# A change to a kernel

A Trainium2 kernel in Tile for eight cores. Each change is traced through the code before it is run; then its result is given, and at the end why.

## The inputs

From the reference program:

~~~python
kernel_name = 'mk_xattn_ffn_d1_seqx_r4_9c85bd'
~~~

The reference program's inputs, by name, type and shape, before any split over the cores:

~~~text
x: bfloat16 [8, 512, 256]
ctx_1024: bfloat16 [8, 512, 256]
L0_xattn_Wq: bfloat16 [256, 256]
L0_xattn_Wkv: bfloat16 [256, 512]
L0_xattn_Wo: bfloat16 [256, 256]
L0_xattn_rel_bias: bfloat16 [32, 16]
L0_ffn_gate_weight: bfloat16 [32, 256]
L0_ffn_e_score_correction_bias: bfloat16 [32]
L0_ffn_experts_gate_up: bfloat16 [32, 256, 256]
L0_ffn_experts_down: bfloat16 [32, 256, 128]
L0_ffn_shared_gate_w: bfloat16 [256, 256]
L0_ffn_shared_up_w: bfloat16 [256, 256]
L0_ffn_shared_down_w: bfloat16 [256, 256]
~~~

## The kernel

This version passes the check below.

~~~python
import numpy as np
import ml_dtypes
from contextlib import ExitStack
from concourse import bass, mybir
from concourse.libnrt import PhysicalAddress, get_dma_mask_from_physical, logical_to_physical_core_id
BF = mybir.dt.bfloat16
F16 = mybir.dt.float16
F32 = mybir.dt.float32
ALU = mybir.AluOpType
ACT = mybir.ActivationFunctionType
AX = mybir.AxisListType
ENG = mybir.EngineType
NH, D, E, NE = 16, 16, 256, 32
NPB = 3
def input_shard_spec():
    ax = ("core_a", "core_b", "hbm")
    return {"x": (ax, None, None), "ctx_1024": (ax, None, None)}
def _bucket(rel):
    rel = np.asarray(rel)
    b = (rel > 0).astype(np.int64) * 16
    a = np.abs(rel)
    af = np.maximum(a, 1).astype(np.float32)
    large = 8 + (np.log(af / np.float32(8)).astype(np.float32) / np.float32(np.log(16.0)) * np.float32(8)).astype(np.int32)
    large = np.minimum(large, 15)
    return b + np.where(a < 8, a, large)
def _const_bucket():
    c = np.zeros((32, 512), np.float32)
    i = np.arange(511)
    c[_bucket(255 - i), i] = 1.0
    return c.astype(ml_dtypes.bfloat16)
def _const_flip():
    return np.eye(128, dtype=np.float32)[::-1].astype(ml_dtypes.bfloat16)
def _const_ident():
    return np.eye(128, dtype=np.float32).astype(np.float16)
def _const_mask():
    p = np.arange(128)
    return ((p[:, None] % 64) // 16 == np.arange(4)[None]).astype(np.float32)
def _const_sel():
    c = np.zeros((32, 8, 128), np.float32)
    for e in range(8):
        c[e, e] = 1.0
    return c.reshape(32, 1024).astype(ml_dtypes.bfloat16)
def kernel(tc, ins, outs):
    nc = tc.nc
    x_d, ctx_d, out_d = ins["x"], ins["ctx_1024"], outs[0]
    wq_d, wkv_d, wo_d, rb_d = ins["L0_xattn_Wq"], ins["L0_xattn_Wkv"], ins["L0_xattn_Wo"], ins["L0_xattn_rel_bias"]
    gate_d, gb_d = ins["L0_ffn_gate_weight"], ins["L0_ffn_e_score_correction_bias"]
    egu_d, ed_d = ins["L0_ffn_experts_gate_up"], ins["L0_ffn_experts_down"]
    sg_d, su_d, sd_d = ins["L0_ffn_shared_gate_w"], ins["L0_ffn_shared_up_w"], ins["L0_ffn_shared_down_w"]
    cb_d = nc.inline_tensor(_const_bucket(), name="c_bucket")
    cf_d = nc.inline_tensor(_const_flip(), name="c_flip")
    ci_d = nc.inline_tensor(_const_ident(), name="c_ident")
    cs_d = nc.inline_tensor(_const_sel(), name="c_sel")
    cm_d = nc.inline_tensor(_const_mask(), name="c_mask")
    with ExitStack() as st:
        cp = st.enter_context(tc.sbuf_pool(name="cp", bufs=1))
        dp = st.enter_context(tc.tile_pool(name="dp", bufs=1, space=bass.MemoryType.DRAM))
        wk = st.enter_context(tc.sbuf_pool(name="wk", bufs=3))
        psm = st.enter_context(tc.psum_pool(name="psm", bufs=1))
        pso = st.enter_context(tc.psum_pool(name="pso", bufs=2))
        pp = st.enter_context(tc.sbuf_pool(name="pp", bufs=8))
        hp = st.enter_context(tc.sbuf_pool(name="hp", bufs=4))
        zz = cp.tile([128, 512], BF, name="zz")
        nc.vector.memset(zz[:], 0.0)
        xt = cp.tile([128, 4, E], BF, name="xt")
        ctx = cp.tile([128, 4, E], BF, name="ctx")
        xv = x_d[:].rearrange("b (t p) h -> p (b t) h", p=128)
        cb = cp.tile([32, 512], BF, name="cb")
        rb = cp.tile([32, 16], BF, name="rb")
        flip = cp.tile([128, 128], BF, name="flip")
        ident = cp.tile([128, 128], F16, name="ident")
        msk = cp.tile([128, 4], F32, name="msk")
        wkv = cp.tile([128, 2, 512], BF, name="wkv")
        wq = cp.tile([128, 2, 256], BF, name="wq")
        wo = cp.tile([128, 2, 256], BF, name="wo")
        selE = cp.tile([32, 8, 128], BF, name="selE")
        gbB = cp.tile([128, 32], BF, name="gbB")
        bfar = cp.tile([128, 2, 2, 4], BF, name="bfar")
        nc.vector.memset(bfar[:], 0.0)
        nh = cp.tile([128, 2], F32, name="nh")
        nc.vector.memset(nh[:], -0.5)
        one1 = cp.tile([128, 128], BF, name="one1")
        nc.vector.memset(one1[:], 1.0)
        onesS = cp.tile([128, 2, 32], BF, name="onesS")
        va = cp.tile([128, 4, 2, 2, 4, 32], F16, name="va")
        for s in range(2):
            nc.vector.memset(onesS[:, s, 16 * s:16 * s + 16], 1.0)
            nc.vector.memset(onesS[:, s, 16 - 16 * s:32 - 16 * s], 0.0)
            nc.vector.memset(va[:, :, :, s, :, 16 - 16 * s:32 - 16 * s], 0.0)
        gT = cp.tile([128, 2, 32], BF, name="gT")
        sgT = cp.tile([128, 2, 256], BF, name="sgT")
        suT = cp.tile([128, 2, 256], BF, name="suT")
        sdT = cp.tile([128, 2, 256], BF, name="sdT")
        wgu = [cp.tile([128, 2, 1024], BF, name=f"wgu{i}") for i in range(8)]
        wd = [cp.tile([128, 1, 1024], BF, name=f"wd{i}") for i in range(8)]
        every = [cp.tile([128, 8, 2, E], BF, name=f"every{h}") for h in range(2)]
        ctxT = cp.tile([128, 2, 512], BF, name="ctxT")
        kr = [cp.tile([128, 512], F16, name=f"kr{c}") for c in range(2)]
        kT = [cp.tile([128, 4, 512], F16, name=f"kT{c}") for c in range(2)]
        qT = [cp.tile([128, 2, 256], F16, name=f"qT{h}") for h in range(2)]
        T = [cp.tile([128, 4, 384], BF, name=f"T{i}") for i in range(4)]
        ew = cp.tile([16, 512], BF, name="ew")
        attnT = [[cp.tile([128, 256], F16, name=f"attnT{h}{c}") for c in range(2)] for h in range(2)]
        xhT = [cp.tile([128, 2, 256], F16, name=f"xhT{h}") for h in range(2)]
        xlT = [cp.tile([128, 2, 256], F16, name=f"xlT{h}") for h in range(2)]
        cB = [cp.tile([128, 32, 256], BF, name=f"cB{h}") for h in range(2)]
        res = [cp.tile([128, 2, E], BF, name=f"res{h}") for h in range(2)]
        def stats(srcs):
            mv = wk.tile([128, 2, 2], F32, name="mv")
            s6s = []
            for i, s in enumerate(srcs):
                s6 = wk.tile([128, 6], F32, name="s6")
                nc.vector.bn_stats(s6[:], s)
                s6s.append(s6)
            for i in range(2):
                nc.vector.bn_aggr(mv[:, i, :], s6s[i][:])
            va_ = wk.tile([128, 2], F32, name="va_")
            nc.vector.tensor_scalar(va_[:], mv[:, :, 1], 1e-5, None, ALU.add)
            rs = wk.tile([128, 2], F32, name="rs")
            nc.gpsimd.tensor_tensor(rs[:], va_[:], nh[:], ALU.pow)
            return mv, rs
        ms = tc.manual_schedule(engines={ENG.PE, ENG.Activation, ENG.DVE, ENG.Pool, ENG.SP})
        ms.__enter__()
        nc.sync.dma_start(out=xt[:, 0:2, :], in_=xv[:, 0:2, :])
        nc.scalar.dma_start(out=ctx[:], in_=ctx_d[:].rearrange("b (t p) h -> p (b t) h", p=128))
        nc.gpsimd.dma_start(out=rb[:], in_=rb_d[:])
        nc.sync.dma_start(out=flip[:], in_=cf_d[:])
        nc.scalar.dma_start(out=wkv[:], in_=wkv_d[:].rearrange("(c p) n -> p c n", p=128))
        nc.gpsimd.dma_start(out=cb[:], in_=cb_d[:])
        nc.scalar.preload_act_table_set("natural_log_exp_and_others")
        nc.sync.dma_start(out=ident[:], in_=ci_d[:])
        nc.sync.dma_start(out=wq[:], in_=wq_d[:].rearrange("(c p) n -> p c n", p=128))
        nc.sync.dma_start(out=msk[:], in_=cm_d[:])
        for side, row in ((0, 15), (1, 31)):
            nc.gpsimd.dma_start(out=bfar[0:128:64, side, :, :], in_=rb_d[row:row + 1, :].rearrange("o (c r a) -> (o r) c a", c=2, r=2))
        nc.sync.dma_start(out=xt[:, 2:4, :], in_=xv[:, 2:4, :])
        nc.sync.dma_start_transpose(out=gT[:], in_=gate_d[:])
        nc.sync.dma_start_transpose(out=sgT[:], in_=sg_d[:])
        nc.sync.dma_start_transpose(out=suT[:], in_=su_d[:])
        def mt(shape, dt):
            return psm.tile(shape, dt, name="mt")
        xns = {}
        def xstats(h):
            xs = [xt[:, 2 * h + i, :] for i in range(2)]
            xns[h] = (xs,) + stats(xs)
        def xnorm(h):
            xs, mv, rs = xns[h]
            xn = wk.tile([128, 2, E], F16, name="xn")
            for i in range(2):
                nc.vector.tensor_scalar(xn[:, i, :], xs[i], mv[:, i, 0:1], rs[:, i:i + 1], ALU.subtract, ALU.mult)
            xns[h] = xn
        def xtrans(h):
            xn = xns[h]
            xnT = wk.tile([128, 2, 256], F16, name="xnT")
            tp = mt([128, 2, 256], F16)
            for c in range(2):
                for i in range(2):
                    nc.tensor.transpose(tp[:, c, 128 * i:128 * i + 128], xn[:, i, 128 * c:128 * c + 128], ident[:])
            nc.vector.tensor_copy(xnT[:], tp[:])
            xns[h] = xnT
        def qproj(h):
            xnT = xns[h]
            qp = mt([128, 2, 256], F32)
            for c in range(2):
                for cc in range(2):
                    nc.tensor.matmul(qp[:, c, :], wq[:, cc, 128 * c:128 * c + 128], xnT[:, cc, :],
                                     start=(c == 0 and cc == 0), stop=(cc == 1), skip_group_check=True)
            for c in range(2):
                nc.vector.tensor_copy(qT[h][:, c], qp[:, c])
        def kproj(c, kp):
            for cc in range(2):
                nc.tensor.matmul(kp[:], wkv[:, cc, 128 * c:128 * c + 128], ctxT[:, cc, :], start=(cc == 0), stop=(cc == 1))
        def kmask(c, a):
            nc.gpsimd.tensor_tensor(kT[c][:, a, :], kr[c][:], msk[:, a:a + 1].broadcast_to([128, 512]), ALU.mult)
        def vproj(kb, vp):
            for c in range(2):
                nc.tensor.matmul(vp[:], ctxT[:, c, 128 * kb:128 * kb + 128], wkv[:, c, 256:512], start=(c == 0), stop=(c == 1))
            return vp
        def vevac(kb, vp):
            vv = vp[:].rearrange("p (c m s d) -> p c m s d", c=2, m=4, s=2)
            nc.vector.tensor_copy(va[:, kb, :, 0, :, 0:16], vv[:, :, :, 0, :])
            nc.vector.tensor_copy(va[:, kb, :, 1, :, 16:32], vv[:, :, :, 1, :])
        with tc.psum_pool(name="ps0", bufs=2) as ps0:
            jk = mt([128, 512], F32)
            def warm(n):
                for _ in range(n):
                    nc.tensor.matmul(jk[:], zz[:, 0:128], zz[:], start=True, stop=True, skip_group_check=True)
            warm(7)
            xstats(0)
            rbp = cp.tile([32, 2, 2, 2, 2], BF, name="rbp")
            for c in range(2):
                nc.vector.tensor_copy(rbp[:, c], rb[:, 8 * c:8 * c + 8].rearrange("b (r a s) -> b s a r", r=2, a=2))
            kps = [ps0.tile([128, 512], F32, name="kp") for _ in range(2)]
            for c in range(2):
                tp = ps0.tile([128, 512], BF, name="tp")
                for t in range(4):
                    nc.tensor.transpose(tp[:, 128 * t:128 * t + 128], ctx[:, t, 128 * c:128 * c + 128], flip[:])
                nc.scalar.copy(ctxT[:, c, :], tp[:])
            xnorm(0)
            wps, kp0 = kps
            nc.tensor.matmul(wps[0:16, :], rbp[:].rearrange("b c s a r -> b (c s a r)"), cb[:], start=True, stop=True)
            nc.scalar.activation(ew[:], wps[0:16, :], ACT.Exp)
            wscr = dp.tile([16, 512], BF, name="wscr")
            nc.scalar.dma_start(out=wscr[:], in_=ew[:])
            base = wscr[:]
            for i in range(4):
                src = bass.AP(base.tensor, base.offset + 4 * i * 512, [[1, 128], [512, 4], [1, 384]])
                nc.sync.dma_start(out=T[i][:], in_=src)
            nc.sync.dma_start(out=wo[:], in_=wo_d[:].rearrange("(c p) n -> p c n", p=128))
            nc.sync.dma_start(out=selE[:], in_=cs_d[:].rearrange("k (e p) -> k e p", e=8))
            nc.sync.dma_start(out=gbB[:], in_=gb_d[:].unsqueeze(0).broadcast_to([128, 32]))
            nc.sync.dma_start_transpose(out=sdT[:], in_=sd_d[:])
            for i in range(8):
                nc.sync.dma_start_transpose(out=wgu[i][:], in_=egu_d[4 * i:4 * i + 4].rearrange("e i h -> (e i) h"))
                nc.sync.dma_start_transpose(out=wd[i][:], in_=ed_d[4 * i:4 * i + 4].rearrange("e h i -> (e h) i"))
            xtrans(0)
            kproj(0, kp0)
            nc.scalar.mul(kT[0][:, 0, :], kp0[:], msk[:, 0:1])
            nc.scalar.mul(kT[0][:, 2, :], kp0[:], msk[:, 2:3])
            qproj(0)
            vps = [vproj(kb, ps0.tile([128, 256], F32, name="tp")) for kb in range(2)]
            nc.vector.tensor_copy(kr[0][:], kp0[:])
            for kb in range(2):
                vevac(kb, vps[kb])
            kmask(0, 1)
            kmask(0, 3)
        def prep():
            vevac(2, vproj(2, mt([128, 256], F32)))
            yield
            vevac(3, vproj(3, mt([128, 256], F32)))
            yield
            kp = mt([128, 512], F32)
            kproj(1, kp)
            nc.vector.tensor_copy(kr[1][:], kp[:])
            kmask(1, 0)
            yield
            xstats(1)
            yield
            kmask(1, 2)
            xnorm(1)
            yield
            xtrans(1)
            yield
            kmask(1, 1)
            qproj(1)
            yield
            yield
            kmask(1, 3)
            yield
        acc, cTs = {}, {}
        def chain(h):
            yield
            acc[h] = psm.tile([128, 2, 256], F32, name="accA") if h == 0 else pso.tile([128, 2, 256], F32, name="os")
            x2 = acc[h]
            for i in range(2):
                nc.tensor.matmul(x2[:, i, :], ident[:], xt[:, 2 * h + i, :], start=(i == 0), stop=False, skip_group_check=True)
                for c in range(2):
                    nc.tensor.matmul(x2[:, i, :], attnT[h][c][:, 128 * i:128 * i + 128], wo[:, c, :], start=False, stop=(c == 1),
                                     skip_group_check=True)
            mv, rs = stats([x2[:, i, :] for i in range(2)])
            yield
            xf, xh, xl = [], [], []
            for i in range(2):
                f = wk.tile([128, E], F32, name="xf")
                nc.vector.tensor_scalar(f[:], x2[:, i, :], mv[:, i, 0:1], rs[:, i:i + 1], ALU.subtract, ALU.mult)
                hi = wk.tile([128, E], F16, name="xh")
                nc.gpsimd.tensor_copy(hi[:], f[:])
                xf.append(f)
                xh.append(hi)
            for i in range(2):
                lo = wk.tile([128, E], F16, name="xl")
                nc.gpsimd.tensor_tensor(lo[:], xf[i][:], xh[i][:], ALU.subtract)
                xl.append(lo)
            yield
            yield
            tp = mt([128, 2, 256], F16)
            for i in range(2):
                for c in range(2):
                    nc.tensor.transpose(tp[:, c, 128 * i:128 * i + 128], xh[i][:, 128 * c:128 * c + 128], ident[:])
            nc.vector.tensor_copy(xhT[h][:], tp[:])
            yield
            tp = mt([128, 2, 256], F16)
            for i in range(2):
                for c in range(2):
                    nc.tensor.transpose(tp[:, c, 128 * i:128 * i + 128], xl[i][:, 128 * c:128 * c + 128], ident[:])
            nc.vector.tensor_copy(xlT[h][:], tp[:])
            yield
            lp = mt([128, 2, 32], F32)
            k = 0
            for i in range(2):
                for src in (xhT[h], xlT[h]):
                    for c in range(2):
                        nc.tensor.matmul(lp[:, i, :], src[:, c, 128 * i:128 * i + 128], gT[:, c, :], start=(k == 0), stop=(k == 7),
                                         skip_group_check=True)
                        k += 1
            sc = wk.tile([128, 2, 32], F32, name="sc")
            if h == 0:
                nc.scalar.activation(sc[:], lp[:], ACT.Exp, scale=-1.0)
                yield
                nc.vector.tensor_scalar(sc[:], sc[:], 1.0, None, ALU.add)
                nc.vector.reciprocal(sc[:], sc[:])
            else:
                nc.scalar.activation(sc[:], lp[:], ACT.Tanh, scale=0.5)
                yield
                nc.vector.tensor_scalar(sc[:], sc[:], 0.5, 0.5, ALU.mult, ALU.add)
            sfc = wk.tile([128, 2, 32], F32, name="sfc")
            nc.vector.tensor_tensor(sfc[:], sc[:], gbB[:].unsqueeze(1).broadcast_to([128, 2, 32]), ALU.add)
            yield
            gm = wk.tile([128, 2, 8], F32, name="gm")
            nc.vector.tensor_reduce(gm[:], sfc[:].rearrange("p t (g e) -> p t g e", e=4), AX.X, ALU.max)
            m8 = wk.tile([128, 2, 8], F32, name="m8")
            gr = wk.tile([128, 2, 8], F32, name="gr")
            for t in range(2):
                nc.vector.max(m8[:, t, :], gm[:, t, :])
            nc.vector.memset(m8[:, :, 4:8], 3.0e38)
            for t in range(2):
                nc.vector.match_replace(gr[:, t, :], m8[:, t, :], gm[:, t, :], -3.0e38)
            nc.vector.tensor_tensor(gr[:], gr[:], gm[:], ALU.not_equal)
            mk = wk.tile([128, 2, 32], F32, name="mk")
            nc.vector.tensor_tensor(mk[:].rearrange("p t (g e) -> p (t g) e", e=4),
                                    sfc[:].rearrange("p t (g e) -> p (t g) e", e=4),
                                    gr[:].rearrange("p t g -> p (t g)").unsqueeze(2).broadcast_to([128, 16, 4]), ALU.mult)
            yield
            t8 = wk.tile([128, 2, 8], F32, name="t8")
            mr = wk.tile([128, 2, 32], F32, name="mr")
            for t in range(2):
                nc.vector.max(t8[:, t, :], mk[:, t, :])
            nc.vector.memset(t8[:, :, 6:8], 3.0e38)
            for t in range(2):
                nc.vector.match_replace(mr[:, t, :], t8[:, t, :], mk[:, t, :], -3.0e38)
            nc.vector.tensor_tensor(mr[:], mr[:], mk[:], ALU.not_equal)
            nc.vector.tensor_tensor(sc[:], sc[:], mr[:], ALU.mult)
            dn = wk.tile([128, 2], F32, name="dn")
            nc.vector.tensor_reduce(dn[:], sc[:], AX.X, ALU.add)
            nc.vector.tensor_scalar(dn[:], dn[:], 1e-20, None, ALU.add)
            nc.vector.reciprocal(dn[:], dn[:])
            cw = wk.tile([128, 2, 32], F16, name="cw")
            nc.vector.scalar_tensor_tensor(cw[:], sc[:], 2.5, dn[:].unsqueeze(2).broadcast_to([128, 2, 32]), ALU.mult, ALU.mult)
            yield
            cps = mt([32, 256], F16)
            for t in range(2):
                nc.tensor.transpose(cps[:, 128 * t:128 * t + 128], cw[:, t, :], ident[:])
            cT = cp.tile([32, 256], BF, name=f"cT{h}")
            nc.vector.tensor_copy(cT[:], cps[:])
            cTs[h] = cT
            cd = dp.tile([32, 256], BF, name=f"cscr{h}")
            nc.sync.dma_start(out=cd[:], in_=cT[:])
            for lo, hi in ((0, 4), (4, 8), (8, 16), (16, 32)):
                nc.sync.dma_start(out=cB[h][:, lo:hi, :],
                                  in_=cd[lo:hi, :].rearrange("e t -> (e t)").unsqueeze(0).broadcast_to([128, 256 * (hi - lo)]))
            yield
        def step(g):
            if g is not None:
                next(g, None)
        pss_cm = tc.psum_pool(name="pss", bufs=2, reuse_waits="tile")
        pss = pss_cm.__enter__()
        pairs = [(h, c, s, kp) for h in range(2) for c in range(2) for s in range(2) for kp in range(2)]
        def scores(pr, gens, tms, both=False):
            h, c, s, kp = pr
            Ps = []
            new = []
            for a_ in range(2):
                a = s + 2 * a_
                sps = pss.tile([128, 2, 2, 256], F32, name="sps")
                far = []
                for b in range(2):
                    kb = 2 * kp + b
                    for r in range(2):
                        nc.tensor.matmul(sps[:, r, b, :], kT[c][64 * r:64 * r + 64, a, 128 * kb:128 * kb + 128],
                                         qT[h][64 * r:64 * r + 64, c, :], start=(b == 0), stop=False,
                                         tile_position=(64 * r, 0), skip_group_check=True)
                    fq = [q for q in range(2) if abs(kb - (2 * h + q)) >= 2]
                    if fq:
                        far.append((b, 128 * fq[0], 128 * fq[-1] + 128))
                for b, lo, hi in far:
                    for r in range(2):
                        nc.tensor.matmul(sps[:, r, b, lo:hi], one1[64 * r:64 * r + 64, 0:128],
                                         bfar[64 * r:64 * r + 64, kp, c, a:a + 1].broadcast_to([64, hi - lo]),
                                         start=False, stop=False, tile_position=(64 * r, 0), skip_group_check=True)
                P = pp.tile([128, 2, 2, 256], BF, name="P")
                nc.scalar.activation(P[:], sps[:], ACT.Exp)
                new.append((pr, a_, P))
                for tm in (tms[:2] if both and a_ == 0 else tms[a_:a_ + 1] if not both else []):
                    tmult(*tm)
                Ps.append(P)
                for g in gens:
                    step(g)
            return Ps, new
        def tmult(pr, a_, P):
            h, c, s, kp = pr
            for b in range(2):
                kb = 2 * kp + b
                nq = [q for q in range(2) if abs(kb - (2 * h + q)) < 2]
                if nq:
                    lo, hi = 128 * nq[0], 128 * nq[-1] + 128
                    j = 256 * h + lo - 128 * (kb - 1)
                    (nc.vector if hi - lo == 256 else nc.gpsimd).tensor_tensor(
                        P[:, :, b, lo:hi], P[:, :, b, lo:hi], T[2 * c + s][:, 2 * a_:2 * a_ + 2, j:j + hi - lo], ALU.mult)
        os_ = {}
        def pv(pr, Ps):
            h, c, s, kp = pr
            if (s, kp) == (0, 0):
                os_[h, c] = pso.tile([128, 2, 256], F32, name="os")
            o = os_[h, c]
            for what in range(2):
                for b in range(2):
                    for m in range(4):
                        w = va[:, 2 * kp + b, c, s, m, :] if what == 0 else onesS[:, s, :]
                        nc.tensor.matmul(o[32 * m:32 * m + 32, what, :], w, Ps[m % 2][:, m // 2, b, :],
                                         start=(what == 0 and (s, kp, b) == (0, 0, 0)), stop=False,
                                         tile_position=(0, 32 * m), skip_group_check=True)
            if (s, kp) == (1, 1) and c == 1:
                rc = wk.tile([128, 256], F32, name="rc")
                nc.scalar.activation(rc[:], o[:, 1, :], ACT.Ln)
                nc.scalar.activation(rc[:], rc[:], ACT.Exp, scale=-1.0)
                nc.vector.tensor_tensor(attnT[h][c][:], o[:, 0, :], rc[:], ALU.mult)
        def norm0(h):
            o = os_[h, 0]
            rc = wk.tile([128, 256], F32, name="rc")
            for k in range(4):
                nc.vector.reciprocal(rc[:, 64 * k:64 * k + 64], o[:, 1, 64 * k:64 * k + 64])
                yield
            nc.vector.tensor_tensor(attnT[h][0][:], o[:, 0, :], rc[:], ALU.mult)
        genP, genA, genB = prep(), chain(0), chain(1)
        q = []
        gens = [genP]
        tms = []
        for n, pr in enumerate(pairs):
            Ps, tms = scores(pr, gens, tms, n == 8)
            q.append((pr, Ps))
            if len(q) > 2:
                pv(*q.pop(0))
            if n == 8:
                pv(*q.pop(0))
                for g in gens:
                    for _ in g:
                        pass
                gens = [genA]
            if n in (5, 13):
                gens = gens + [norm0(n // 8)]
        for tm in tms:
            tmult(*tm)
        pss_cm.__exit__(None, None, None)
        pv(*q.pop(0))
        for g in gens[::-1]:
            for _ in g:
                pass
        psg = st.enter_context(tc.psum_pool(name="psg", bufs=2, reuse_waits="tile"))
        def gu(h, n):
            up = psg.tile([128, 2, 256], F32, name="up")
            gp = psg.tile([128, 2, 256], F32, name="gp")
            for which, dst in ((1, up), (0, gp)):
                for j in range(2):
                    for c in range(2):
                        if n == 0:
                            w = (suT if which else sgT)[:, c, 128 * j:128 * j + 128]
                        else:
                            e = 2 * (n - 1) + j
                            w = wgu[e // 4][:, c, 256 * (e % 4) + 128 * which:256 * (e % 4) + 128 * which + 128]
                        nc.tensor.matmul(dst[:, j, :], w, xhT[h][:, c, :], start=(j == 0 and c == 0), stop=(c == 1),
                                         skip_group_check=True)
            cb_ = None
            if h == 0 and 1 <= n <= NPB:
                cb_ = mt([128, 2, 256], F32)
                for j in range(2):
                    nc.tensor.matmul(cb_[:, j, :], selE[:, 2 * (n - 1) + j, :], cTs[0][:], start=(j == 0), stop=True, skip_group_check=True)
            return up, gp, cb_
        def gact(h, n, up, gp, cb_):
            sg = hp.tile([128, 2, 256], BF, name="sg")
            nc.scalar.activation(sg[:], gp[:], ACT.Silu)
            hh = hp.tile([128, 2, 256], BF, name="hh")
            if n == 0:
                nc.vector.tensor_tensor(hh[:], sg[:], up[:], ALU.mult)
            else:
                uc = hp.tile([128, 2, 256], BF, name="uc")
                if cb_ is not None:
                    nc.vector.tensor_tensor(uc[:], sg[:], up[:], ALU.mult)
                    nc.vector.tensor_tensor(hh[:], uc[:], cb_[:], ALU.mult)
                else:
                    nc.vector.tensor_tensor(uc[:], up[:], cB[h][:, 2 * (n - 1):2 * n, :], ALU.mult)
                    nc.vector.tensor_tensor(hh[:], sg[:], uc[:], ALU.mult)
            return hh
        def down(h, n, hh):
            for j in range(2):
                if n == 0:
                    w = sdT[:, j, :]
                else:
                    e = 2 * (n - 1) + j
                    w = wd[e // 4][:, 0, 256 * (e % 4):256 * (e % 4) + 256]
                for t in range(2):
                    nc.tensor.matmul(acc[h][:, t, :], hh[:, j, 128 * t:128 * t + 128], w,
                                     start=False, stop=(n == 16 and j == 1), skip_group_check=True)
            if n == 16:
                for t in range(2):
                    if t == 0:
                        nc.scalar.copy(res[h][:, t, :], acc[h][:, t, :])
                    else:
                        nc.vector.tensor_copy(res[h][:, t, :], acc[h][:, t, :])
        prev = None
        for h in range(2):
            for n in range(17):
                ug = gu(h, n)
                if (h, n) == (0, 0):
                    pv(*q.pop(0))
                hh = gact(h, n, *ug)
                if prev is not None:
                    down(*prev)
                if h == 0 and n >= NPB:
                    step(genB)
                if h == 0 and 8 <= n < 16:
                    k = n - 8
                    nc.gpsimd.memset(every[k // 4][:, 2 * (k % 4):2 * (k % 4) + 2], 0.0)
                prev = (h, n, hh)
            if h == 0:
                for _ in genB:
                    pass
        down(*prev)
        out_v = out_d[:].rearrange("r (t p) h -> p r t h", p=128)
        with tc.collective(replica_groups=[list(range(8))], shared_outs=[every[0][:], every[1][:]], sems=2) as cc:
            for arm in tc.SwitchCoreId([ENG.Pool], n=512):
                r = arm.logical % 8
                if r != 0:
                    me = arm.pa.phys
                    dst = logical_to_physical_core_id(arm.logical - r, arm.node_id_4, trn_type="TRN2")
                    pa = PhysicalAddress.from_phys(dst)
                    mask = get_dma_mask_from_physical(me, dst)
                    es = [k for k in range(16) if mask >> k & 1][:8]
                    m8_ = sum(1 << k for k in es)
                    for h in range(2):
                        cc.remote_dma(every[h][:, r, :, :], res[h][:], remote_sem=cc.sems[h], pid=pa.pnc, routing_id=pa.rid,
                                      dma_engine_mask=m8_)
                else:
                    cc.wait_entry_barrier(synchronizes=[every[0][:], every[1][:]])
                    for h in range(2):
                        cc.wait_inc(cc.sems[h], 7 * 8, acquire=[every[h][:]])
        for h in range(2):
            nc.sync.dma_start(out=out_v[:, 0, 2 * h:2 * h + 2], in_=res[h][:])
            for r in range(1, 8):
                eng = nc.sync if h == 0 or r % 2 == 0 else nc.scalar
                eng.dma_start(out=out_v[:, r, 2 * h:2 * h + 2], in_=every[h][:, r, :, :])
        ms.__exit__(None, None, None)
~~~

## The check

Each version is built for the chip and then run in the instruction-level simulator with its race detector on. The run must end, and the outputs must be finite and agree with the reference within bounds. A version can fail by a data race, a semaphore race, a deadlock, NaN or inf, wrong values, a read of memory that it has not written, or a refusal by the build. The simulator fills memory that was never written with NaN and refuses most reads of bytes that still belong to an earlier tile. Tile gives a tile its slot at its first write; tiles of one tag take their slots in the order in which the code first writes them, while other ready work may be reordered; a deadlock over slots is found when the kernel is built.

## Change 1, to the kernel above

~~~diff
--- before.py
+++ after.py
@@ -93,7 +93,7 @@
         sdT = cp.tile([128, 2, 256], BF, name="sdT")
         wgu = [cp.tile([128, 2, 1024], BF, name=f"wgu{i}") for i in range(8)]
         wd = [cp.tile([128, 1, 1024], BF, name=f"wd{i}") for i in range(8)]
-        every = [cp.tile([128, 8, 2, E], BF, name=f"every{h}") for h in range(2)]
+        every = [cp.tile([128, 2, 8, E], BF, name=f"every{h}") for h in range(2)]
         ctxT = cp.tile([128, 2, 512], BF, name="ctxT")
         kr = [cp.tile([128, 512], F16, name=f"kr{c}") for c in range(2)]
         kT = [cp.tile([128, 4, 512], F16, name=f"kT{c}") for c in range(2)]
@@ -190,14 +190,14 @@
             rbp = cp.tile([32, 2, 2, 2, 2], BF, name="rbp")
             for c in range(2):
                 nc.vector.tensor_copy(rbp[:, c], rb[:, 8 * c:8 * c + 8].rearrange("b (r a s) -> b s a r", r=2, a=2))
-            kps = [ps0.tile([128, 512], F32, name="kp") for _ in range(2)]
             for c in range(2):
                 tp = ps0.tile([128, 512], BF, name="tp")
                 for t in range(4):
                     nc.tensor.transpose(tp[:, 128 * t:128 * t + 128], ctx[:, t, 128 * c:128 * c + 128], flip[:])
                 nc.scalar.copy(ctxT[:, c, :], tp[:])
             xnorm(0)
-            wps, kp0 = kps
+            wps = ps0.tile([16, 512], F32, name="kp")
+            kp0 = psm.tile([128, 512], F32, name="accA")
             nc.tensor.matmul(wps[0:16, :], rbp[:].rearrange("b c s a r -> b (c s a r)"), cb[:], start=True, stop=True)
             nc.scalar.activation(ew[:], wps[0:16, :], ACT.Exp)
             wscr = dp.tile([16, 512], BF, name="wscr")
@@ -218,7 +218,7 @@
             nc.scalar.mul(kT[0][:, 0, :], kp0[:], msk[:, 0:1])
             nc.scalar.mul(kT[0][:, 2, :], kp0[:], msk[:, 2:3])
             qproj(0)
-            vps = [vproj(kb, ps0.tile([128, 256], F32, name="tp")) for kb in range(2)]
+            vps = [vproj(kb, pso.tile([128, 256], F32, name="os")) for kb in range(2)]
             nc.vector.tensor_copy(kr[0][:], kp0[:])
             for kb in range(2):
                 vevac(kb, vps[kb])
@@ -237,15 +237,16 @@
             xstats(1)
             yield
             kmask(1, 2)
+            yield
             xnorm(1)
             yield
+            kmask(1, 1)
+            yield
             xtrans(1)
             yield
-            kmask(1, 1)
+            kmask(1, 3)
+            yield
             qproj(1)
-            yield
-            yield
-            kmask(1, 3)
             yield
         acc, cTs = {}, {}
         def chain(h):
@@ -271,6 +272,7 @@
                 lo = wk.tile([128, E], F16, name="xl")
                 nc.gpsimd.tensor_tensor(lo[:], xf[i][:], xh[i][:], ALU.subtract)
                 xl.append(lo)
+            yield
             yield
             yield
             tp = mt([128, 2, 256], F16)
@@ -336,6 +338,8 @@
             nc.vector.reciprocal(dn[:], dn[:])
             cw = wk.tile([128, 2, 32], F16, name="cw")
             nc.vector.scalar_tensor_tensor(cw[:], sc[:], 2.5, dn[:].unsqueeze(2).broadcast_to([128, 2, 32]), ALU.mult, ALU.mult)
+            yield
+            yield
             yield
             cps = mt([32, 256], F16)
             for t in range(2):
@@ -409,18 +413,18 @@
                         nc.tensor.matmul(o[32 * m:32 * m + 32, what, :], w, Ps[m % 2][:, m // 2, b, :],
                                          start=(what == 0 and (s, kp, b) == (0, 0, 0)), stop=False,
                                          tile_position=(0, 32 * m), skip_group_check=True)
-            if (s, kp) == (1, 1) and c == 1:
+            if (s, kp) == (1, 1) and (h, c) == (0, 1):
                 rc = wk.tile([128, 256], F32, name="rc")
                 nc.scalar.activation(rc[:], o[:, 1, :], ACT.Ln)
                 nc.scalar.activation(rc[:], rc[:], ACT.Exp, scale=-1.0)
                 nc.vector.tensor_tensor(attnT[h][c][:], o[:, 0, :], rc[:], ALU.mult)
-        def norm0(h):
-            o = os_[h, 0]
+        def norm(h, c):
+            o = os_[h, c]
             rc = wk.tile([128, 256], F32, name="rc")
             for k in range(4):
                 nc.vector.reciprocal(rc[:, 64 * k:64 * k + 64], o[:, 1, 64 * k:64 * k + 64])
                 yield
-            nc.vector.tensor_tensor(attnT[h][0][:], o[:, 0, :], rc[:], ALU.mult)
+            nc.vector.tensor_tensor(attnT[h][c][:], o[:, 0, :], rc[:], ALU.mult)
         genP, genA, genB = prep(), chain(0), chain(1)
         q = []
         gens = [genP]
@@ -437,14 +441,10 @@
                         pass
                 gens = [genA]
             if n in (5, 13):
-                gens = gens + [norm0(n // 8)]
+                gens = gens + [norm(n // 8, 0)]
         for tm in tms:
             tmult(*tm)
         pss_cm.__exit__(None, None, None)
-        pv(*q.pop(0))
-        for g in gens[::-1]:
-            for _ in g:
-                pass
         psg = st.enter_context(tc.psum_pool(name="psg", bufs=2, reuse_waits="tile"))
         def gu(h, n):
             up = psg.tile([128, 2, 256], F32, name="up")
@@ -496,20 +496,29 @@
                         nc.scalar.copy(res[h][:, t, :], acc[h][:, t, :])
                     else:
                         nc.vector.tensor_copy(res[h][:, t, :], acc[h][:, t, :])
+        def chainB():
+            yield from norm(1, 1)
+            yield from chain(1)
+        genB = chainB()
         prev = None
         for h in range(2):
             for n in range(17):
                 ug = gu(h, n)
                 if (h, n) == (0, 0):
-                    pv(*q.pop(0))
+                    for i in q:
+                        pv(*i)
+                    for g in gens[::-1]:
+                        for _ in g:
+                            pass
                 hh = gact(h, n, *ug)
                 if prev is not None:
                     down(*prev)
-                if h == 0 and n >= NPB:
+                if h == 0 and n >= 1:
+                    step(genB)
                     step(genB)
                 if h == 0 and 8 <= n < 16:
                     k = n - 8
-                    nc.gpsimd.memset(every[k // 4][:, 2 * (k % 4):2 * (k % 4) + 2], 0.0)
+                    nc.gpsimd.memset(every[k // 4][:, (k % 4) // 2, 4 * (k % 2):4 * (k % 2) + 4], 0.0)
                 prev = (h, n, hh)
             if h == 0:
                 for _ in genB:
@@ -527,7 +536,7 @@
                     es = [k for k in range(16) if mask >> k & 1][:8]
                     m8_ = sum(1 << k for k in es)
                     for h in range(2):
-                        cc.remote_dma(every[h][:, r, :, :], res[h][:], remote_sem=cc.sems[h], pid=pa.pnc, routing_id=pa.rid,
+                        cc.remote_dma(every[h][:, :, r, :], res[h][:], remote_sem=cc.sems[h], pid=pa.pnc, routing_id=pa.rid,
                                       dma_engine_mask=m8_)
                 else:
                     cc.wait_entry_barrier(synchronizes=[every[0][:], every[1][:]])
@@ -535,7 +544,6 @@
                         cc.wait_inc(cc.sems[h], 7 * 8, acquire=[every[h][:]])
         for h in range(2):
             nc.sync.dma_start(out=out_v[:, 0, 2 * h:2 * h + 2], in_=res[h][:])
-            for r in range(1, 8):
-                eng = nc.sync if h == 0 or r % 2 == 0 else nc.scalar
-                eng.dma_start(out=out_v[:, r, 2 * h:2 * h + 2], in_=every[h][:, r, :, :])
+            for t in range(2):
+                nc.sync.dma_start(out=out_v[:, 1:8, 2 * h + t], in_=every[h][:, t, 1:8, :])
         ms.__exit__(None, None, None)
~~~

### Trace

1. The diff in order, without judgement.
- `every` becomes `[128, 2, 8, E]`: same bytes, axes t and r swapped.
- `kps` goes; `wps` is a `[16, 512]` tile of tag `kp`, and `kp0` takes tag `accA` in `psm`.
- `vps` moves from ps0 tag `tp` to pso tag `os`.
- `prep` is reordered: `kmask(1,1)` and `kmask(1,3)` come earlier, `qproj(1)` last.
- `chain` gains one yield before the xh transpose and two before `cps`.
- `pv` keeps its Ln/Exp normalisation only for (0,1); `norm0(h)` becomes `norm(h, c)`.
- The last two `pv` calls and the generator drain move behind `gu(0,0)`.
- `chainB` runs `norm(1,1)` and then `chain(1)`, two steps per trip from n = 1.
- The memset, remote DMA and output DMA indices follow the new layout.

2. PSUM space. psm holds mt and accA, one bank each, and pso holds two os banks. ps0 has tags kp and tp at two bufs each, so four banks, 8 in all. pss is two 4 KiB tiles (4 banks); psg is up and gp twice (4 banks). `kp0` is 512 fp32, 2 KiB, one bank; `vps` is 1 KiB in a one-bank slot. The eight-bank limit in the Trainium skill's PSUM page holds.

3. Does `kp0` in accA block the later accA tile? It is written by `kproj(0, kp0)` and read by two `nc.scalar.mul` and `nc.vector.tensor_copy(kr[0][:], kp0[:])`, all inside the ps0 block. The next accA is `acc[0]`, written in genA's second step at n = 9. All readers stand earlier on their engines, so the slot comes free without a cycle.

4. Tag `os`, two slots, in order of first write: vps0, vps1, os00 (pv of pair 0, n = 2), os01, os10, os11, accB. vps0 and vps1 are read by `vevac` before the scores loop. os00 is read by `norm(0,0)`, appended at n = 5 after pair 3 was issued; it needs five steps and gets six in n = 6..8. os01 is read by pair 7's `pv`, forced at n = 8.
The queue after n = 8 is [8], so n = 9 pops nothing, n = 10 pops 8, n = 13 pops 11, n = 14 pops 12, and n = 15 pops 13. os10 is first written at n = 10 and os11 at n = 14, each after the slot's older readers. accB needs os10's slot, whose last reader is the final multiply of `norm(1,0)`. That generator gets four steps at n = 14 and 15, and its multiply comes in the drain at (0,0), before genB's first step at n = 1. No slot cycle.

5. `prep` timing, two steps per pair. Steps 1 and 2 (n = 0) write va for kb 2 and 3; their first use is pv of pair 1 at n = 3. Step 3 gives kr[1] and kT[1][0], step 5 kT[1][2]; both are used at n = 4, after eight steps. Step 7 gives a = 1. Step 9 gives a = 3 after the first half of n = 4; pair 6 reads it. Step 10 fills qT[1] at the end of n = 4; pair 8 reads it. xnorm at step 6 and xtrans at step 8 precede qproj. Every producer is written before its consumer.

6. Is genA finished before `gu(0,0)` reads xhT[0]? genA now has 14 yields, and n = 9..15 gives 14 steps. Step 2 fills acc, 6 xhT, 7 xlT, 8 logits, 11 cw, 14 cT and the cB DMAs. So xhT[0] and cTs[0] are written before `gu(0,0)` and `gu(0,1)`; the drain merely ends the generator.

7. Moved pv calls. After the loop q holds pairs 14 and 15; `for i in q: pv(*i)` issues both. Their multiplies by T are emitted by `for tm in tms` (pair 15) or in scores(15) (pair 14), before the pv. P has eight slots and no further P is allocated, so holding four is harmless. Can `gu(0,0)` on PE wait on something behind it? It needs the pss banks freed by already issued Exps, plus xhT[0]; neither needs a later PE instruction. Then pv runs, then norm's multiply.

8. chainB. Steps 1-4 (n = 1, 2) do the four 64-column reciprocals of os11, after pair 15's pv in trip 0. Step 5 multiplies into attnT[1][1] and reaches chain's first yield. Step 6 (n = 3) builds accB from attnT[1][0] and attnT[1][1], both written by then. Step 18 (n = 10 - 1 = 9) issues cT and cB[1]; the h = 1 reads begin much later. The reciprocal covers 4 x 64 = 256 columns, and exp(-ln x) and 1/x agree within rounding.

9. The mt slot with cb_: at n = 1..3 `gu` writes cb_ and `gact` reads it before `step(genB)`. No chain step leaves an mt tile unread across a yield: lp is read by the Tanh before it. In n = 1..3 genB reaches at most step 6, which uses os and no mt. A single slot thus alternates in code order.

10. has_written on accB: the first matmul has start at i = 0 and clears the bank, so i = 1 overwrites then accumulates, as the PSUM page describes. The same bank's later `down` adds with start false. vps leaves bits set, but os00's first matmul in each column tile m carries start, which clears its own quadrant.

11. The every layout. Memset for k%4 = 0, 1, 2, 3 covers (t 0, r 0:4), (0, 4:8), (1, 0:4), (1, 4:8): the full tile for each of two tiles. The remote destination `every[h][:, :, r, :]` is [128, 2, 256] with row step 2048 elements, matching res [128, 2, 256]. Dim 0 alone steps partitions, which the Trainium skill's SBUF page demands; the runs are 512 bytes.
Does the count 7 * 8 still fit? The engine mask still names eight engines, so seven senders give 56. No unusual rule for strided remote destinations appears in the printed lines.

12. Output: `out_v[:, 1:8, 2 * h + t]` is [128, 7, 256], and `every[h][:, t, 1:8, :]` is [128, 7, 256], r against r. For h, t = 0..1 the blocks 0..3 are covered, and r = 0 comes from res. The reads follow the collective, where `acquire=[every[h][:]]` names the whole tile.

13. Forecast. No step ends in a fault. The riskiest new access is the strided remote write, closed by matching shapes, the full memset and the unchanged 56 count; next is os slot reuse by accB, closed by the norm(1,0) drain in trip (0,0). A pass is expected.

Verdict before the run: it passes the check (chance of passing: 88 in 100).

### Result

The version was refused by the build.

~~~text
AssertionError: expected contiguous dims after the partition dim: ap=[[4096, 128], [2048, 2], [1, 256]]
~~~

## Trying a fix

Each printed number belongs to the remote destination. In `every` as `[128, 2, 8, E]` a row has 2 * 8 * 256 = 4096 elements and one t plane has 8 * 256 = 2048. So `every[h][:, :, r, :]` is `[[4096, 128], [2048, 2], [1, 256]]`: 256 elements, a gap of 1792, then 256 more. The remote send wants one run after the partition dim. Step 11 of the trace derived that step but accepted it because the shapes match. The swapped axes in the changed `every` line set this off. A repair that keeps one send per half has to give each sender's r one run of 512 elements, which `[128, 8, 2, E]` does. Two sends per half would also be contiguous, but would double the 7 * 8 count. Plain output DMAs can take the step instead, so only the layout lines go back, with the memset and output indices matched to them.

~~~diff
--- before.py
+++ after.py
@@ -94,5 +94,5 @@
         wgu = [cp.tile([128, 2, 1024], BF, name=f"wgu{i}") for i in range(8)]
         wd = [cp.tile([128, 1, 1024], BF, name=f"wd{i}") for i in range(8)]
-        every = [cp.tile([128, 2, 8, E], BF, name=f"every{h}") for h in range(2)]
+        every = [cp.tile([128, 8, 2, E], BF, name=f"every{h}") for h in range(2)]
         ctxT = cp.tile([128, 2, 512], BF, name="ctxT")
         kr = [cp.tile([128, 512], F16, name=f"kr{c}") for c in range(2)]
@@ -519,5 +519,5 @@
                 if h == 0 and 8 <= n < 16:
                     k = n - 8
-                    nc.gpsimd.memset(every[k // 4][:, (k % 4) // 2, 4 * (k % 2):4 * (k % 2) + 4], 0.0)
+                    nc.gpsimd.memset(every[k // 4][:, 2 * (k % 4):2 * (k % 4) + 2], 0.0)
                 prev = (h, n, hh)
             if h == 0:
@@ -537,5 +537,5 @@
                     m8_ = sum(1 << k for k in es)
                     for h in range(2):
-                        cc.remote_dma(every[h][:, :, r, :], res[h][:], remote_sem=cc.sems[h], pid=pa.pnc, routing_id=pa.rid,
+                        cc.remote_dma(every[h][:, r, :, :], res[h][:], remote_sem=cc.sems[h], pid=pa.pnc, routing_id=pa.rid,
                                       dma_engine_mask=m8_)
                 else:
@@ -546,4 +546,4 @@
             nc.sync.dma_start(out=out_v[:, 0, 2 * h:2 * h + 2], in_=res[h][:])
             for t in range(2):
-                nc.sync.dma_start(out=out_v[:, 1:8, 2 * h + t], in_=every[h][:, t, 1:8, :])
+                nc.sync.dma_start(out=out_v[:, 1:8, 2 * h + t], in_=every[h][:, 1:8, t, :])
         ms.__exit__(None, None, None)
~~~

The send becomes the passing kernel's own: 512 adjacent elements per partition, eight engines, a count of 56. The memset again covers all eight rows. The merged output DMAs stay; each reads `[128, 7, 256]` with a step of 512 elements and writes the same shape. New is only that stepped local source. The main risk is a fault in the reordered pv calls, chainB or the os slots, which the build refusal may have hidden; the slot and generator orders recount without a cycle. Chance of passing: 87 in 100.

The patched version passed the check.

The run confirms that the repaired send and the stepped output source build and agree with the reference in the simulator; the patched version was not run on a chip. No hunk was tested alone. The patch cures the fault for the check without adding order. It gives up the swapped layout of `every`, with the one run per partition that each output DMA read from it, and keeps the merged output DMAs. The printed lines show no other send to mend.

## Why change 1 failed

The deciding rule comes from the build's message: the destination given to `cc.remote_dma` must be contiguous in the dimensions after the partition one. The message names no call, but of the access patterns that the diff changes only that destination has the printed steps and counts. The kernel before the change kept it because r stood outside t in `every`, so fixing r left each partition one run of 1024 bytes. The other operand, `res[h][:]`, is contiguous in every version.

On a chip. The build refuses this version, so no program exists and nothing reaches a chip.

The trace in hindsight. Step 11 went wrong. It accepted the send on equal shapes and on an argument about dim 0 alone. Its words "the runs are 512 bytes" already showed the break, for the old slice gave one run of twice that length. It then closed with "No unusual rule for strided remote destinations appears in the printed lines", which takes the absence of a printed rule for permission. The printed code shows the loss of contiguity; that it is refused rests on a builder rule that the message supplies.

One smaller error does not bear on the result: step 1 says that the last two `pv` calls move behind `gu(0,0)`, but pair 15's call already stood there before the change; only pair 14's call and the generator drain moved. Step 13 names the send as riskiest but closes it with shapes, the memset and the count, none of which tests contiguity.

To carry over. When a change permutes a buffer's axes, write out step and count of each remote DMA operand sliced from it, and check that the dimensions after the partition form one contiguous run; if a send is split, recount the announced increments.
